# A change to a kernel

A Trainium2 kernel in raw Bass. Each change is traced through the code before it is run; then its result is given, and at the end why.

## The inputs

From the reference program:

~~~python
kernel_name = 'mk_metaformer_d4_conv_nhwc256_r4_afb31f'
~~~

The reference program's inputs, by name, type and shape:

~~~text
x: float32 [16, 16, 16, 64]
L0_conv_w1: float32 [64]
L0_conv_b1: float32 [1]
L0_conv_w2: float32 [64]
L0_conv_b2: float32 [1]
L0_conv_w3: float32 [64]
L0_conv_b3: float32 [1]
L0_ffn_attention_mask: float32 [8, 1, 1, 1024]
L0_ffn_wr: float32 [64, 1]
L0_ffn_br: float32 [1]
L0_ffn_w1: float32 [64, 256]
L0_ffn_b1: float32 [256]
L0_ffn_w2: float32 [256, 64]
L0_ffn_b2: float32 [64]
L1_conv_om_kernel: float32 [3, 3, 64, 27]
L1_conv_om_bias: float32 [27]
L1_conv_kernel: float32 [576, 64]
L1_conv_bias: float32 [64]
L1_ffn_gate_w: float32 [64, 8]
L1_ffn_gate_b: float32 [8]
L1_ffn_W1: float32 [8, 64, 128]
L1_ffn_b1: float32 [8, 128]
L1_ffn_W2: float32 [8, 128, 64]
L1_ffn_b2: float32 [8, 64]
L2_conv_W: float32 [64, 64]
L2_ffn_router_w: float32 [8, 64]
L2_ffn_w1: float32 [8, 64, 64]
L2_ffn_b1: float32 [8, 64]
L2_ffn_w2: float32 [8, 64, 64]
L2_ffn_b2: float32 [8, 64]
L3_conv_w: float32 [64, 64, 3, 3]
L3_conv_b: float32 [64]
L3_conv_u1: complex64 [64, 1, 1, 1]
L3_conv_u2: complex64 [1, 64, 1, 1]
L3_conv_u3: complex64 [1, 1, 3, 1]
L3_ffn_Wr: float32 [64, 8]
L3_ffn_br: float32 [8]
L3_ffn_ln_g: float32 [8, 64]
L3_ffn_ln_b: float32 [8, 64]
L3_ffn_W1: float32 [8, 64, 256]
L3_ffn_b1: float32 [8, 256]
L3_ffn_W2: float32 [8, 256, 64]
L3_ffn_b2: float32 [8, 64]
~~~

## The kernel

This version passes the check below. Parts that the changes do not touch are left out, as marked.

~~~python
from contextlib import ExitStack
import concourse.bass as bass
from concourse import mybir
F32 = mybir.dt.float32
F32R = mybir.dt.float32r
BF16 = mybir.dt.bfloat16
I32 = mybir.dt.int32
ALU = mybir.AluOpType
ACT = mybir.ActivationFunctionType
AX = mybir.AxisListType
P = 128
C = 64
IMG = 16
NT = 4
BLK = NT * P
PIX = IMG * IMG
E = 8
NB = 8
# ... lines 19 to 27 left out
MOE = {3: 8, 5: 4, 7: 16}
CHUNK0 = {1: 0, 3: 16, 5: 80, 7: 112}
MOE0 = {3: 0, 5: 8, 7: 16}
STEP0 = {0: 0, 1: 4, 2: 8, 4: 16}
BIAS_AT = {3: 3, 5: 1, 7: 7}
CREDIT = 2
def metaformer(nc, a, out):
    ctx = ExitStack()
    with ctx:
        def sb(name, shape, dt=F32):
            return ctx.enter_context(nc.sbuf_tensor(name, shape, dt))
        def sem(name):
            return ctx.enter_context(nc.semaphore(name))
        banks = ctx.enter_context(nc.psum_tensor("banks", [P, 8, 512], F32))
        bank = [banks[:, i, :] for i in range(8)]
        X = sb("X", [P, NB * NT, C])
        V = [sb(f"V{u}", [P, NT, C]) for u in range(2)]
        XN = sb("XN", [P, NT, C])
        VT = [sb(f"VT{u}", [C, BLK]) for u in range(2)]
        VS = [sb(f"VS{u}", [P, BLK], F32R) for u in range(2)]
        region = sb("region", [P, 2 * NT * TAPS * C])
        scratch = sb("scratch", [P, 4096])
        def view(t, start, dims):
            size = 1
            for d in dims:
                size *= d
            ap = t[:, start:start + size]
            if len(dims) == 2:
                return ap.rearrange("p (a b) -> p a b", a=dims[0])
            return ap.rearrange("p (a b c) -> p a b c", a=dims[0], b=dims[1])
        VP = [sb(f"VP{u}", [P, 2, IMG + 2, IMG + 2], F32R) for u in range(2)]
        yt = sb("yt", [P, PIX])
# ... lines 60 to 63 left out
        ident = sb("ident", [P, P])
        identb = sb("identb", [P, P], BF16)
        ones = sb("ones", [P, PIX])
        neghalf = sb("neghalf", [P, NT])
        euler = sb("euler", [P, NT * E])
        prio = sb("prio", [P, NT, E])
        before = sb("before", [P, 2, PIX])
# ... lines 71 to 81 left out
        x1 = sb("x1", [P, NT])
        hi1 = sb("hi1", [P, 2])
        lo1 = sb("lo1", [P, 2])
        phi = sb("phi", [P, NT])
# ... lines 86 to 92 stand in the diff
        egate = sb("egate", [P, NT])
        gate = sb("gate", [P, NT])
        junk = sb("junk", [P, PIX])
        W2b = sb("W2b", [P, 2, C])
        b1b = sb("b1b", [P, 2])
        b2b = sb("b2b", [1, C])
        wrow = sb("wrow", [P, BLK])
# ... lines 100 to 105 left out
        OMK = view(scratch, 0, (TAPS, 3 * TAPS))
        OMK_hi = sb("OMK_hi", [P, TAPS, 3 * TAPS], F32R)
        OMK_lo = sb("OMK_lo", [P, TAPS, 3 * TAPS], F32R)
        omb = sb("omb", [3 * TAPS, 1])
        omt = sb("omt", [3 * TAPS, BLK])
        KC = view(scratch, 256, (TAPS, C))
        KC_hi = sb("KC_hi", [P, TAPS * C], F32R)
        KC_lo = sb("KC_lo", [P, TAPS * C], F32R)
# ... lines 114 to 120 left out
        HT = sb("HT", [HAT, 2, 2, BLK], BF16)
        XR = sb("XR", [P, 3, BLK])
        S = view(scratch, 0, (3, 2, BLK))
        Z = [view(region, u * NT * TAPS * C, (NT, TAPS * C)) for u in range(2)]
        Wg = {3: sb("Wg3", [P, E]), 5: sb("Wg5", [P, E]), 7: sb("Wg7", [C, E])}
        bg = {3: sb("bg3", [P, E]), 7: sb("bg7", [P, E])}
        W1 = {1: view(region, 0, (2, P)), 3: view(region, 256, (E, P)), 5: view(region, 1280, (E // 2, P)),
              7: view(region, 1792, (2 * E, P))}
        W1_hi = {s: sb(f"W1_hi{s}", [P, W1[s].shape[1], P], F32R) for s in W1}
        W1_lo = {s: sb(f"W1_lo{s}", [P, W1[s].shape[1], P], F32R) for s in W1}
        W2 = {3: sb("W2_3", [P, E, C]), 5: sb("W2_5", [P, E // 2, 2 * C]), 7: sb("W2_7", [P, 2 * E, C])}
        b1 = {3: sb("b1_3", [P, E]), 5: sb("b1_5", [P, E // 2]), 7: sb("b1_7", [P, 2 * E])}
        b2 = {3: sb("b2_3", [E, C]), 5: sb("b2_5", [E, C]), 7: sb("b2_7", [E, C])}
        wgrow = sb("wgrow", [E, C])
        lng = sb("lng", [E, 2, C])
        lngT = sb("lngT", [P, 2, E])
        hid = view(scratch, 0, (4, BLK))
        lg = sb("lg", [P, NT, E])
        ex = sb("ex", [P, NT, E])
        mx = sb("mx", [P, NT])
        sc = sb("sc", [P, NT, E])
        oh1 = sb("oh1", [P, NT, E])
        oh2 = sb("oh2", [P, NT, E])
        l2 = sb("l2", [P, NT, E])
        zz = sb("zz", [P, NT])
        cw = [sb(f"cw{u}", [P, NT, E]) for u in range(2)]
        cwT = sb("cwT", [E, BLK])
        prod = view(scratch, 4 * BLK, (NT, E, C))
# ... lines 149 to 152 left out
        relu = [view(region, 2 * BLK * u, (2, BLK)) for u in range(2)]
        sim = [view(region, 2 * BLK * (2 + u), (2, BLK)) for u in range(2)]
        tval = [sb(f"tval{u}", [P, NT, C]) for u in range(2)]
        Ko = sb("Ko", [C, C, TAPS])
        Ki = sb("Ki", [C, TAPS, C])
        Ki_hi = sb("Ki_hi", [P, TAPS, C], F32R)
        Ki_lo = sb("Ki_lo", [P, TAPS, C], F32R)
        c6b = sb("c6b", [P, C])
        ct = sb("ct", [C, BLK])
# ... lines 162 to 179 left out
        nsq = sb("nsq", [P, 4])
        nrm = sb("nrm", [P, 4])
        half = sb("half", [P, 4])
        minus1 = sb("minus1", [P, 1])
# ... lines 184 to 189 stand in the diff
        pool_step = sem("pool_step")
        consts_ready = sem("consts_ready")
        setup_ready = sem("setup_ready")
        set_pe = sem("set_pe")
        set_vec = sem("set_vec")
# ... lines 195 to 198 left out
        vt_ready = sem("vt_ready")
# ... lines 200 to 257 left out
        x_v = a["x"].rearrange("b h w c -> (b h w) c").rearrange("(t p) c -> p t c", p=P)
        out_v = out.rearrange("b h w c -> (b h w) c").rearrange("(t p) c -> p t c", p=P)
        def row(ap):
            return ap.rearrange("(o n) -> o n", o=1)
        def col(ap):
# ... lines 263 to 274 stand in the diff
            (bg[3][:], bcast(a["L1_ffn_gate_b"], P)),
            (W2[3][:], a["L1_ffn_W2"].rearrange("e h c -> h e c")),
            (b1[3][:], a["L1_ffn_b1"].rearrange("e h -> h e")), (b2[3][:], a["L1_ffn_b2"]),
            (We[:], a["L2_conv_W"]),
            (wgrow[:], a["L2_ffn_router_w"]),
            (b1[5][0:C], a["L2_ffn_b1"].rearrange("(n v) h -> v h n", v=2)[0]),
            (b1[5][C:P], a["L2_ffn_b1"].rearrange("(n v) h -> v h n", v=2)[1]),
            (b2[5][:], a["L2_ffn_b2"]),
            (c6b[:], bcast(a["L3_conv_b"], P)),
            (Wg[7][:], a["L3_ffn_Wr"]), (bg[7][:], bcast(a["L3_ffn_br"], P)),
            (lng[:, 0, :], a["L3_ffn_ln_g"]), (lng[:, 1, :], a["L3_ffn_ln_b"]),
            (W2[7][:].rearrange("h (e j) c -> h e j c", j=2), a["L3_ffn_W2"].rearrange("e (j h) c -> h e j c", j=2)),
            (b1[7][:].rearrange("h (e j) -> h e j", j=2), a["L3_ffn_b1"].rearrange("e (j h) -> h e j", j=2)),
            (b2[7][:], a["L3_ffn_b2"]),
            (W2[5][0:C, :, 0:C], a["L2_ffn_w2"].rearrange("(n v) h c -> v h n c", v=2)[0]),
# ... lines 290 to 298 stand in the diff
                (Wg[3][rows], a["L1_ffn_gate_w"]),
                (W1[1][rows], a["L0_ffn_w1"].rearrange("c (n p) -> c n p", p=P)),
                (W1[3][rows], a["L1_ffn_W1"].rearrange("e c h -> c e h")),
                (W1[5][rows].rearrange("c n (v h) -> c (n v) h", v=2), a["L2_ffn_w1"].rearrange("e c h -> c e h")),
                (W1[7][rows].rearrange("c (e j) h -> c e (j h)", j=2), a["L3_ffn_W1"].rearrange("e c h -> c e h")),
            ]
        def trips(eng, s, body):
            with eng.Fori(0, NB // 2 - 1) as i:
                body(i, s, s, 0)
            body(NB // 2 - 1, s, s + 1, NB)
# ... lines 309 to 314 left out
        def pair(p):
            return banks[:, 2 + 2 * p:4 + 2 * p, :]
        def turned_hats(j):
# ... lines 318 to 324 stand in the diff
                sp.dma_start(dst, src).then_inc(w_loaded, 16)
            with sp.Fori(0, NB) as b:
                sp.wait_ge(block_done, b + (7 * NB + 1 + CREDIT))
                sp.dma_start(out_v[:, bass.ds(b * NT, NT), :], X[:, bass.ds(b * NT, NT), :]).then_inc(stored, 16)
            sp.wait_ge(stored, 16 * NB)
        @block.gpsimd
        def _(pool):
            steps = [0]
            def link(ins):
                steps[0] += 1
                ins.then_inc(pool_step, 1)
                pool.wait_ge(pool_step, steps[0])
# ... lines 337 to 344 left out
            pool.memset(ident[:], 0.0)
            link(pool.memset(spread[:], 0.0))
            link(pool.affine_select(out=ident[:], in_=ident[:], compare_op=ALU.not_equal, fill=1.0, base=0,
                                    pattern=[[-1, P]], channel_multiplier=1))
            link(pool.tensor_copy(identb[:], ident[:]))
            pool.memset(before[:], 1.0).then_inc(consts_ready, 1)
            pool.wait_ge(consts_ready, 1)
            link(pool.affine_select(out=before[:], in_=before[:], compare_op=ALU.is_gt, fill=0.0, base=0,
                                    pattern=[[P, 2], [-1, PIX]], channel_multiplier=1))
            link(pool.iota(prio[:], [[0, NT], [-1, E]], base=E, channel_multiplier=0,
# ... lines 355 to 373 left out
            pool.nop().then_inc(consts_ready, 1)
            def add(out, x, y):
                link(pool.tensor_tensor(out, x, y, ALU.add))
            def sub(out, x, y):
                link(pool.tensor_tensor(out, x, y, ALU.subtract))
            def mul(out, x, y):
                link(pool.tensor_tensor(out, x, y, ALU.mult))
# ... lines 381 to 398 left out
            def seg1(n):
# ... lines 400 to 416 left out
                pool.nop().then_inc(ch_req, 1)
            def times_q(t):
                for r2 in range(2):
                    ins = pool.tensor_tensor(cp[0:C, r2], t[:, r2:r2 + 1, :].to_broadcast([C, 2, TAPS]), qv[0:C], ALU.mult)
# ... lines 421 to 431 left out
            def seg2(n):
# ... lines 433 to 438 left out
                pool.nop().then_inc(ch_req, 1)
# ... lines 440 to 442 left out
            def inverse(j, norm, scale):
                if scale is None:
                    link(pool.tensor_scalar(factor(11), norm, 1e-12, None, ALU.add))
                else:
                    link(pool.tensor_scalar(factor(11), norm, scale, 1e-12, ALU.mult, ALU.add))
                link(pool.tensor_tensor(factor(j), factor(11), minus1[:], ALU.pow))
            def seg3(n):
# ... lines 450 to 463 left out
                pool.tensor_scalar(Mm[:].rearrange("p r k -> p (r k)"), msum[:, 0:2 * TAPS], factor(10), None, ALU.mult)
                pool.tensor_scalar(vc[:, 0], dc[:, 1, 0], factor(3), None, ALU.mult)
                pool.tensor_scalar(vc[:, 1], dc[:, 1, 1], factor(3), -1.0, ALU.mult, ALU.mult)
                link(pool.tensor_scalar(va[:], au[:], scl[0:C, 9:10], None, ALU.mult))
                pool.nop().then_inc(ch_req, 1)
                rewind()
# ... lines 470 to 476 stand in the diff
            pool.wait_ge(ch_act, 2)
            link(pool.tensor_copy(Mm[:].rearrange("p r k -> p (r k)"), msum[:, 0:2 * TAPS]))
            rewind()
            def sigma():
# ... lines 481 to 485 left out
                pool.tensor_tensor(invsig[:], factor(0), factor(1), ALU.mult).then_inc(sig_ready, 1)
            def prep(b, s):
                if s == 8:
                    return
                pool.wait_ge(var_ready, b + (NB * s + 1))
# ... lines 491 to 498 left out
            def body(i, s, s_next, wrap):
                for u in range(2):
                    step = None if s not in STEP0 else i * 2 + (STEP0[s] + u) if s == 2 else i + STEP0[s]
# ... lines 502 to 509 left out
                    if s in MOE and (u == 0 or not wrap):
# ... lines 511 to 516 left out
            for s in range(8):
                prep(1, s)
                if s in MOE:
# ... lines 520 to 524 left out
        def _(act):
            def copy_turned(dst, ready):
                for h in range(2):
                    ins = act.activation(dst.rearrange("c (m h n) -> c m h n", m=2, h=2)[:, :, h, :],
                                         bank[6][h * C:(h + 1) * C, 0:2 * P].rearrange("c (m n) -> c m n", m=2), ACT.Copy)
                ins.then_inc(ready, 1)
            def pad(b, s, u):
                act.wait_ge(vt_ready, b + (NB * s + 1))
                act.activation(VP[u][:, :, 1:IMG + 1, 1:IMG + 1],
                               VS[u][:].rearrange("c (m y x) -> c m y x", m=2, y=IMG), ACT.Copy).then_inc(vp_ready, 1)
            def prep(b, s, u, padded=True):
                act.wait_ge(v_turned, b + (NB * s + 1 + CREDIT))
# ... lines 537 to 544 left out
            def slot1(n):
                act.wait_ge(ch_pe, n * 3 + 3)
                act.activation(T1[:], bank[6][0:C, 256:256 + 2 * TAPS].rearrange("p (k r) -> p r k", r=2),
                               ACT.Copy).then_inc(ch_act, 1)
# ... lines 549 to 553 left out
            def slot3(n):
                act.wait_ge(ch_pe, n * 3 + 5)
                act.activation(msum[:], bank[6][:, 280:280 + 2 * TAPS + 4], ACT.Copy).then_inc(ch_act, 1)
# ... lines 557 to 613 left out
            def ht_out(g, slot, taps):
                act.wait_ge(ht_psum, g + 1)
                act.activation(HT[:, slot, 0:taps, :].rearrange("r k n -> r (k n)"),
                               bank[7][0:HAT, 0:taps * BLK // 2].bitcast(BF16), ACT.Copy).then_inc(ht_ready, 1)
# ... lines 618 to 637 left out
            def deform_stage(i, s, s_next, wrap):
                for u in range(2):
# ... lines 640 to 648 left out
                    slot1(b + STEP0[s])
# ... lines 650 to 671 left out
                    slot2(b + STEP0[s])
# ... lines 673 to 678 left out
                    slot3(b + STEP0[s])
# ... lines 680 to 685 left out
            def expert_stage(i, s, s_next, wrap):
                per = MOE[s]
                for u in range(2):
                    m = i * 2 + (MOE0[s] + u)
                    for c in range(per):
                        hidden(i, u, s, c, ACT.Gelu, b1[s][:, c:c + 1])
                        if c == 1:
                            act.wait_ge(cw_turned, m + 1)
                            act.activation(cwT[:], bank[6][0:E, :], ACT.Copy).then_inc(cwt_ready, 1)
                    prep_ahead(i, u, s, s_next, wrap)
            def similarities(m, u):
                for j in range(2):
                    act.wait_ge(e_psum, m + (j + 1))
                    act.activation(relu[u][:, j, :], bank[2 * u + j][:, :], ACT.Relu).then_inc(relu_ready, 1)
                act.wait_ge(relu_ready, m + 2)
                act.activation(sim[u].rearrange("p m n -> p (m n)"), relu[u].rearrange("p m n -> p (m n)"),
# ... lines 702 to 711 stand in the diff
                for u in range(2):
                    prep_ahead(i, u, s, s_next, wrap)
            act.preload_act_table(ACT.Exp)
            slot2(-1)
# ... lines 716 to 731 left out
                trips(act, s, stage)
        @block.tensor
        def _(pe):
            pe.sem_inc(v_turned, CREDIT)
# ... lines 736 to 753 stand in the diff
                ins.then_inc(ch_pe, 1)
            def contract(vec):
                m = bank[6][:, 280:280 + 2 * TAPS]
# ... lines 757 to 760 left out
            def slot1(n):
                pe.wait_ge(ch_req, n * 3 + 1)
                pe.matmul(bank[6][:, 276:277], ones[0:C, 0:P], ones[0:C, 0:1], start=True, stop=True)
                times(lambda k: Ko[:, :, k], va)
            def slot2(n):
# ... lines 766 to 768 left out
                times(lambda k: Ki[:, k, :], vb)
            def slot3(n):
                pe.wait_ge(ch_act, n * 3 + 4)
# ... lines 772 to 778 stand in the diff
            contract(va)
            pe.wait_ge(ch_act, 2)
            def turn_v(b, s, u):
                if s or not isinstance(b, int) or b:
                    pe.wait_ge(vt_ready, b + NB * s)
                if s == 7 and (not isinstance(b, int) or b):
                    pe.wait_ge(xt_ready, b)
                pe.wait_ge(v_ready, b + (NB * s + 1))
                for m in range(2):
                    ins = pe.transpose(bank[6][:, m * P:(m + 1) * P], V[u][:, 2 * m:2 * m + 2, :].rearrange("p t c -> p (t c)"),
                                       ident[:])
                ins.then_inc(v_turned, 1)
            def turn_xn(b, s, u):
                if s == 7:
                    pe.wait_ge(xn_ready, b + 1)
                    pe.wait_ge(vt_ready, b + (NB * s + 1))
                    for m in range(2):
                        ins = pe.transpose(bank[6][:, m * P:(m + 1) * P], XN[:, 2 * m:2 * m + 2, :].rearrange("p t c -> p (t c)"),
                                           ident[:])
# ... lines 798 to 817 left out
            def gate_start(s):
                pe.wait_ge(vt_ready, 1)
                gate_rows(0, 0)
                prep(1, s, 1)
            def gate_stage(i, s, s_next, wrap):
                for u in range(2):
                    b = i * 2 + u
                    pe.wait_ge(vt_ready, b + 2)
                    (slot1 if u == 0 else slot3)(i + STEP0[s])
# ... lines 827 to 829 left out
                    if u == 0:
                        slot2(i + STEP0[s])
                    pe.wait_ge(ch_act, i * 3 + (3 * STEP0[s] + 4 + u))
                    prep_ahead(prep, i, u, s, s_next, wrap)
            def topk_stage(i, s, s_next, wrap):
                for u in range(2):
                    b = i * 2 + u
                    pe.wait_ge(vt_ready, b + (NB * s + 1))
                    pe.wait_ge(block_done, b + (NB * s + 1))
                    exact(bank[2 + u][:, :], rep_hi[:, 2, :], rep_lo[:, 2, :], u).then_inc(b_row, 1)
                    for c in range(2):
                        pe.wait_ge(h_ready, i * 4 + (2 * u + c + 1))
                        exact(bank[c][:, :], W1_hi[1][:, c, :], W1_lo[1][:, c, :], u).then_inc(h_psum, 1)
                    pe.wait_ge(vt_ready, b + (NB * s + 2))
# ... lines 844 to 853 left out
                    pe.wait_ge(ch_act, i * 3 + (3 * STEP0[s] + 4 + u))
# ... lines 855 to 924 left out
            def deform_stage(i, s, s_next, wrap):
                for u in range(2):
# ... lines 927 to 960 left out
                    pe.wait_ge(block_done, b + (NB * s + CREDIT))
# ... lines 962 to 992 left out
                    pe.wait_ge(vt_ready, b + (NB * s + 3) if more else NB * s + NB + 1)
# ... lines 994 to 1032 left out
            def expert_stage(i, s, s_next, wrap):
                per = MOE[s]
                for u in range(2):
# ... lines 1036 to 1038 left out
                    if more:
                        pe.wait_ge(vt_ready, b + (NB * s + 2))
# ... lines 1041 to 1045 left out
                    def first(c):
                        n = i * (2 * per) + (CHUNK0[s] + u * per + c)
                        pe.wait_ge(h_ready, n + 1)
                        exact(bank[c % 2][:, :], W1_hi[s][:, c, :], W1_lo[s][:, c, :], u).then_inc(h_psum, 1)
                    def second(c):
# ... lines 1051 to 1053 left out
                        for t in range(NT):
                            if c == 0:
                                pe.wait_ge(y_used, i * (2 * NT) + (NT * (MOE0[s] + u) + t + 1))
                            tok = slice(t * P, (t + 1) * P)
# ... lines 1058 to 1062 left out
                    if s != 5:
                        pe.wait_ge(h_ready, i * (2 * per) + (CHUNK0[s] + u * per + 1))
                        for _ in range(4):
                            exact(bank[0][:, :], W1_hi[s][:, 0, :], W1_lo[s][:, 0, :], u)
                    first(0)
                    for c in range(per):
                        if c + 1 < per:
                            first(c + 1)
                        if c == 0:
                            pe.wait_ge(cw_ready, m + 1)
                            pe.wait_ge(xt_ready if s == 7 else vt_ready, b + (2 if s == 7 else NB * s + 2) if more
                                       else NB * (1 if s == 7 else s + 1) + (0 if s == 7 else 1))
                            for t in range(NT):
                                ins = pe.transpose(bank[6][0:E, t * P:(t + 1) * P], cw[u][:, t, :], ident[:])
# ... lines 1077 to 1088 left out
            def attention_products(u):
# ... lines 1090 to 1093 left out
                for t in range(NT):
                    m = t // 2
                    ins = pe.matmul(bank[2 * u + m][:, (t % 2) * PIX:(t % 2 + 1) * PIX], VT[u][:, t * P:(t + 1) * P],
                                    VT[u][:, m * PIX:(m + 1) * PIX], start=True, stop=True)
                    if t % 2:
                        ins.then_inc(e_psum, 1)
            def attention_start(s):
                attention_products(0)
                prep(1, s, 1)
# ... lines 1103 to 1115 stand in the diff
                    for t in range(NT):
                        m = t // 2
                        for j in range(2):
                            o = j * PIX + (t % 2) * P
# ... lines 1120 to 1122 left out
                    if u == 0:
                        slot2(i + STEP0[s])
                    pe.wait_ge(ch_act, i * 3 + (3 * STEP0[s] + 4 + u))
                    prep_ahead(prep, i, u, s, s_next, wrap)
            def conv_stage(i, s, s_next, wrap):
                for u in range(2):
                    b = i * 2 + u
                    pe.wait_ge(vp_ready, b + (NB + 1))
                    pe.wait_ge(block_done, b + (NB * s + 1))
                    for k in range(TAPS):
                        for j, kernel in enumerate((Ki_hi, Ki_lo)):
                            ins = pe.matmul(bank[4 + u][0:C, :], kernel[:, k, :], window(u, slice(0, 2), k),
# ... lines 1135 to 1137 left out
                    pe.wait_ge(yt_ready, b + (NB + 1))
                    pe.matmul(bank[2 + u][:, PIX:PIX + 1], ones[0:C, 0:P], ones[0:C, 0:1], start=True, stop=True)
                    for t in range(NT):
                        ins = pe.transpose(bank[2 + u][:, t * C:(t + 1) * C], ct[:, t * P:(t + 1) * P], ident[0:C, 0:C])
                    ins.then_inc(y_turned, 1)
            prep(0, 0, 0)
            for s, stage in enumerate((gate_stage, topk_stage, deform_stage, expert_stage, attention_stage,
                                       expert_stage, conv_stage, expert_stage)):
                if s:
                    pe.wait_ge(block_done, NB * s + CREDIT)
                if s == 2:
                    deform_start(s)
                elif s in MOE:
                    expert_start(s)
                elif s == 0:
                    gate_start(s)
# ... lines 1154 to 1159 stand in the diff
        def _(vec):
            steps = [0]
            def mark(ins):
                steps[0] += 1
                ins.then_inc(vec_step, 1)
            def settle():
                vec.wait_ge(vec_step, steps[0])
            def link(ins):
                mark(ins)
                settle()
            def rewind():
                if steps[0]:
                    settle()
                vec.sem_clear(vec_step)
                steps[0] = 0
            vec.sem_inc(block_done, CREDIT)
            vec.sem_inc(h_ready, CREDIT)
            vec.sem_inc(y_used, NT)
# ... lines 1178 to 1184 stand in the diff
                mark(vec.tensor_tensor(rep_lo[:, j, :], w, rep_hi[:, j, :].bitcast(F32), ALU.subtract))
            mark(vec.tensor_scalar(prow_i[:, 0:1], pint[:], 4, None, ALU.logical_shift_right))
            link(vec.tensor_scalar(prow_i[:, 1:2], pint[:], IMG - 1, None, ALU.bitwise_and))
            link(vec.tensor_copy(prow[:], prow_i[:]))
            for j in range(2):
                mark(vec.tensor_scalar(grid[:, j], grid[:, j], prow[:, j:j + 1], None, ALU.add))
# ... lines 1191 to 1224 stand in the diff
                settle()
                for t in range(NT):
                    mark(vec.bn_aggr(moments[:, t, :], stats[:, t, :]))
                settle()
                vec.tensor_scalar(vareps[:], moments[:, :, 1], eps, None, ALU.add).then_inc(ready, 1)
            def prep_stats(b, s):
                if s == 0:
                    vec.wait_ge(x_loaded, b * 16 + 16)
                stats_of(lambda t: X[:, bass.ds(b * NT + t, 1), :].rearrange("p o c -> p (o c)"), EPS_OF[s], var_ready)
            def prep_norm(b, s, u):
                vec.wait_ge(rstd_ready, b + (NB * s + 1))
                vec.wait_ge(v_turned, b + (NB * s + 1))
                for t in range(NT):
                    ins = vec.tensor_scalar(V[u][:, t, :], X[:, bass.ds(b * NT + t, 1), :].rearrange("p o c -> p (o c)"),
                                            moments[:, t, 0:1], rstd[:, t:t + 1], ALU.subtract, ALU.mult)
                ins.then_inc(v_ready, 1)
                if s == 7:
                    vec.wait_ge(v_ready, b + (NB * s + 1))
                    stats_of(lambda t: V[u][:, t, :], EPS_T, var2_ready)
                    vec.wait_ge(rstd2_ready, b + 1)
                    if not isinstance(b, int) or b:
                        vec.wait_ge(xn_turned, b)
                    for t in range(NT):
                        ins = vec.tensor_scalar(XN[:, t, :], V[u][:, t, :], moments[:, t, 0:1], rstd[:, t:t + 1],
                                                ALU.subtract, ALU.mult)
                    ins.then_inc(xn_ready, 1)
            def prep_split(b, s, u):
                if s in SPLIT0:
                    vec.wait_ge(hi_ready, b + (SPLIT0[s] + 1))
                    for h in range(2):
                        part = [VS[u][j * C:(j + 1) * C].rearrange("c (m h n) -> c m h n", m=2, h=2)[:, :, h, :] for j in range(2)]
                        v = bank[6][h * C:(h + 1) * C, 0:2 * P].rearrange("c (m n) -> c m n", m=2)
                        ins = vec.tensor_tensor(part[1], v, part[0].bitcast(F32), ALU.subtract)
                    ins.then_inc(xt_ready if s == 7 else vt_ready, 1)
# ... lines 1259 to 1269 left out
            def xblock(b):
                return X[:, bass.ds(b * NT, NT), :]
            def gate_stage(i, s, s_next, wrap):
                for u in range(2):
                    b = i * 2 + u
                    rows = bank[2 * u][:, :].rearrange("p (m n) -> p m n", m=2)
                    vec.wait_ge(a_rows, b + 1)
                    mark(vec.tensor_reduce(rowmax[:], rows, AX.X, ALU.max))
                    mark(vec.tensor_reduce(rowmin[:], rows, AX.X, ALU.min))
                    mark(vec.tensor_scalar(x1[:], bank[4 + u][:, 0:NT], gbias[:, 1:2], None, ALU.add))
                    settle()
                    mark(vec.tensor_scalar(hi1[:], rowmax[:], gbias[:, 0:1], None, ALU.add))
                    mark(vec.tensor_scalar(lo1[:], rowmin[:], gbias[:, 0:1], None, ALU.add))
                    mark(vec.tensor_scalar(xb1[:], x1[:], gbias[:, 0:1], None, ALU.mult))
                    settle()
                    for m in range(2):
                        mark(vec.tensor_scalar(phi[:, 2 * m:2 * m + 2], x1[:, 2 * m:2 * m + 2], hi1[:, m:m + 1], None, ALU.mult))
                        mark(vec.tensor_scalar(plo[:, 2 * m:2 * m + 2], x1[:, 2 * m:2 * m + 2], lo1[:, m:m + 1], None, ALU.mult))
                    settle()
                    link(vec.tensor_tensor(phi[:], phi[:], plo[:], ALU.max))
                    vec.tensor_tensor(ebias[:], xb1[:], phi[:], ALU.subtract).then_inc(a_bias, 1)
                    ahead(prep_stats, i, u, s, s_next, wrap)
                    vec.wait_ge(a_exp, b + 1)
                    for t in range(NT):
                        m = t // 2
                        mark(vec.scalar_tensor_tensor(junk[:], bank[2 * u + 1][:, m * PIX:(m + 1) * PIX], gbias[:, 2:3],
                                                      Ex[:, t, :], ALU.add, ALU.mult, accum_out=num[:, t:t + 1]))
                        settle()
                    link(vec.reciprocal(den[:], den[:]))
                    vec.tensor_tensor(feats[:], num[:], den[:], ALU.mult).then_inc(a_feat, 1)
# ... lines 1300 to 1310 left out
            def topk_stage(i, s, s_next, wrap):
                for u in range(2):
# ... lines 1313 to 1341 left out
                    vec.wait_ge(block_done, b + (NB * s + 1 + CREDIT))
            def hats_distances(b):
# ... lines 1344 to 1350 left out
                vec.nop().then_inc(dist_ready, 1)
                link(vec.tensor_scalar(mask[:], emask[:], 1.0, 0.5, ALU.add, ALU.mult))
                mark(vec.reciprocal(mask[:], mask[:]))
            def hats_masked(b):
# ... lines 1355 to 1359 left out
                vec.nop().then_inc(hat_ready, 1)
            def hats_rest(g, v):
# ... lines 1362 to 1366 left out
                vec.nop().then_inc(hat_ready, 1)
# ... lines 1368 to 1373 left out
            def products(n, k, p):
# ... lines 1375 to 1378 left out
                vec.tensor_tensor(S[:, k % 3], pair(p), xr, ALU.mult).then_inc(s_ready, 1)
# ... lines 1380 to 1389 left out
            def deform_stage(i, s, s_next, wrap):
                for u in range(2):
# ... lines 1392 to 1422 left out
                    vec.tensor_scalar(yt[:], bank[1][:, 0:PIX], kcb[:], None, ALU.add).then_inc(yt_ready, 1)
# ... lines 1424 to 1427 left out
                    vec.wait_ge(block_done, b + (NB * s + 1 + CREDIT))
            def wide(ap):
                return ap.rearrange("p (t o) -> p t o", o=1).to_broadcast([P, NT, E])
            def choose(m, s):
# ... lines 1432 to 1439 left out
                vec.nop().then_inc(lg_ready, 1)
# ... lines 1441 to 1450 left out
            def weigh(m, s, u):
# ... lines 1452 to 1461 left out
                vec.nop().then_inc(cw_ready, 1)
# ... lines 1463 to 1469 left out
            def expert_stage(i, s, s_next, wrap):
                per = MOE[s]
                for u in range(2):
# ... lines 1473 to 1484 left out
                    vec.nop().then_inc(b2_used, 1)
# ... lines 1486 to 1489 left out
                    for t in range(NT):
                        mark(vec.tensor_tensor(prod[:, t], bank[2 + t][:, :].rearrange("p (e c) -> p e c", e=E),
                                               cw[u][:, t, :].rearrange("p (e o) -> p e o", o=1).to_broadcast([P, E, C]), ALU.mult))
                        settle()
                        vec.sem_inc(y_used, 1)
                    for t in range(NT):
                        mark(vec.tensor_reduce(summed[:, t, :], prod[:, t].rearrange("p e c -> p c e"), AX.X, ALU.add))
                    settle()
                    vec.tensor_tensor(xblock(b), XV[:], summed[:], ALU.add).then_inc(block_done, 1)
                    rewind()
                    vec.wait_ge(block_done, b + (NB * s + 1 + CREDIT))
            def attention_values(b, u):
                link(vec.tensor_tensor(tmp[:], V[u][:], V[u][:], ALU.mult))
                link(vec.tensor_reduce(ssq[:], tmp[:], AX.X, ALU.add))
# ... lines 1504 to 1506 left out
                vec.tensor_tensor(tval[u][:], bank[7][:, 256:512].rearrange("p (t c) -> p t c", t=NT), scale_of(u),
                                  ALU.mult).then_inc(tval_ready, 1)
            def scale_of(u):
                return inv2[u][:].rearrange("p (t o) -> p t o", o=1).to_broadcast([P, NT, C])
            def attention_stage(i, s, s_next, wrap):
                for u in range(2):
# ... lines 1513 to 1518 left out
                    link(vec.tensor_tensor(tmp[:], bank[4 + u][:, 0:256].rearrange("p (t c) -> p t c", t=NT), scale_of(u), ALU.mult))
                    vec.tensor_tensor(xblock(b), xblock(b), tmp[:], ALU.add).then_inc(block_done, 1)
                    ahead(prep_split, i, u, s, s_next, wrap)
                    rewind()
                    vec.wait_ge(block_done, b + (NB * s + 1 + CREDIT))
            def conv_stage(i, s, s_next, wrap):
                for u in range(2):
# ... lines 1526 to 1531 left out
                    vec.wait_ge(y_ready, b + (NB + 1))
                    vec.tensor_copy(ct[:], bank[4 + u][0:C, :]).then_inc(yt_ready, 1)
                    vec.wait_ge(sig_ready, 1)
                    vec.wait_ge(y_turned, b + (NB + 1))
                    vec.scalar_tensor_tensor(xblock(b), bank[2 + u][:, 0:PIX].rearrange("p (t c) -> p t c", t=NT),
                                             invsig[:, 0:1], tmp[:], ALU.mult, ALU.add).then_inc(block_done, 1)
                    rewind()
                    vec.wait_ge(block_done, b + (NB * s + 1 + CREDIT))
# ... lines 1540 to 1542 left out
            rewind()
            for s, stage in enumerate((gate_stage, topk_stage, deform_stage, expert_stage, attention_stage,
                                       expert_stage, conv_stage, expert_stage)):
                if s == 2:
                    deform_start(s)
# ... lines 1548 to 1553 stand in the diff
                    if s == 4:
                        attention_values(0, 0)
                    rewind()
                trips(vec, s, stage)
_SPLIT = {"L3_conv_u1": "u1", "L3_conv_u2": "u2", "L3_conv_u3": "u3"}
_UNUSED = ("L0_ffn_attention_mask",)
def kernel(**inputs):
# ... lines 1561 to 1566 left out
    for name, value in inputs.items():
# ... lines 1568 to 1570 left out
        if name in _SPLIT:
            name = _SPLIT[name]
            v = v.reshape(-1).view(_np.float32).reshape(-1, 2)
# ... lines 1574 to 1579 left out
~~~

## The check

Each version is built for the chip and then run in the instruction-level simulator with its race detector on. The run must end, and the outputs must be finite and agree with the reference within bounds. A version can fail by a data race, a semaphore race, a deadlock, NaN or inf, wrong values, a read of memory that it has not written, or a refusal by the build. The simulator fills memory that was never written with NaN and refuses most reads of bytes that still belong to an earlier tile.

## Change 1, to the kernel above

~~~diff
--- before.py
+++ after.py
@@ -86,7 +86,7 @@
         plo = sb("plo", [P, NT])
         xb1 = sb("xb1", [P, NT])
         ebias = sb("ebias", [P, NT])
-        Ex = view(region, 0, (NT, PIX))
+        Ex = view(scratch, 4 * BLK, (NT, PIX))
         den = sb("den", [P, NT])
         num = sb("num", [P, NT])
         feats = sb("feats", [P, NT])
@@ -184,6 +184,7 @@
         scl = sb("scl", [P, 12])
         invsig = sb("invsig", [P, 1])
         x_loaded = sem("x_loaded")
+        first_loaded = sem("first_loaded")
         w_loaded = sem("w_loaded")
         w2_zeroed = sem("w2_zeroed")
         vec_step = sem("vec_step")
@@ -263,12 +264,14 @@
             return ap.rearrange("(n o) -> n o", o=1)
         def bcast(ap, n):
             return row(ap).to_broadcast([n, ap.shape[0]])
-        loads = [
+        first_loads = [
             (gbias[:, 0:1], bcast(a["L0_conv_b1"], P)), (gbias[:, 1:2], bcast(a["L0_conv_b2"], P)),
             (gbias[:, 2:3], bcast(a["L0_conv_b3"], P)), (gbias[:, 3:4], bcast(a["L0_ffn_br"], P)),
             (Ko[:], a["L3_conv_w"].rearrange("o i h w -> o i (h w)")),
             (va[:], a["u1"]), (vb[:], a["u2"]),
             (ubc[:].rearrange("p h r -> p (h r)"), bcast(a["u3"].rearrange("h r -> (h r)"), P)),
+        ]
+        loads = [
             (W2b[:], a["L0_ffn_w2"].rearrange("(n p) c -> p n c", p=P)),
             (b1b[:], a["L0_ffn_b1"].rearrange("(n p) -> p n", p=P)), (b2b[:], row(a["L0_ffn_b2"])),
             (omb[:], col(a["L1_conv_om_bias"])),
@@ -290,9 +293,11 @@
             (W2[5][C:P, :, C:2 * C], a["L2_ffn_w2"].rearrange("(n v) h c -> v h n c", v=2)[1]),
         ]
         for rows in (slice(0, C), slice(C, P)):
-            loads += [
+            first_loads += [
                 (gcol[rows, 0:1], col(a["L0_conv_w1"])), (gcol[rows, 1:2], col(a["L0_conv_w2"])),
                 (gcol[rows, 2:3], col(a["L0_conv_w3"])), (gcol[rows, 3:4], a["L0_ffn_wr"]),
+            ]
+            loads += [
                 (OMK[rows], a["L1_conv_om_kernel"].rearrange("h w c f -> c (h w) f")),
                 (KC[rows], a["L1_conv_kernel"].rearrange("(k c) f -> c k f", c=C)),
                 (kcb[rows], col(a["L1_conv_bias"])),
@@ -318,7 +323,11 @@
             return bank[7][0:HAT, j * BLK // 2:(j + 1) * BLK // 2].bitcast(BF16)
         @block.sync
         def _(sp):
-            for b in range(NB):
+            for b in range(2):
+                sp.dma_start(X[:, NT * b:NT * b + NT, :], x_v[:, NT * b:NT * b + NT, :]).then_inc(x_loaded, 16)
+            for dst, src in first_loads:
+                sp.dma_start(dst, src).then_inc(first_loaded, 16)
+            for b in range(2, NB):
                 sp.dma_start(X[:, NT * b:NT * b + NT, :], x_v[:, NT * b:NT * b + NT, :]).then_inc(x_loaded, 16)
             sp.wait_ge(w2_zeroed, 1)
             for dst, src in loads:
@@ -470,7 +479,7 @@
             def rewind():
                 pool.sem_clear(pool_step)
                 steps[0] = 0
-            pool.wait_ge(w_loaded, 16 * len(loads))
+            pool.wait_ge(first_loaded, 16 * len(first_loads))
             link(pool.tensor_scalar(vb[:, 1:2], vb[:, 1:2], -1.0, None, ALU.mult))
             link(pool.tensor_copy(vc[:], ubc[:].rearrange("p h r -> p r h")))
             pool.nop().then_inc(ch_req, 1)
@@ -702,10 +711,12 @@
                                ACT.Square).then_inc(sim_ready, 1)
             def attention_stage(i, s, s_next, wrap):
                 for u in range(2):
+                    if u == 1:
+                        slot3(i + STEP0[s])
                     if u == 0 or not wrap:
                         similarities(i * 4 + 2 * (u + 1), 1 - u)
-                    (slot1 if u == 0 else slot3)(i + STEP0[s])
                     if u == 0:
+                        slot1(i + STEP0[s])
                         slot2(i + STEP0[s])
                     prep_ahead(i, u, s, s_next, wrap)
             def conv_stage(i, s, s_next, wrap):
@@ -736,18 +747,22 @@
             pe.sem_inc(l2_done, 4)
             pe.sem_inc(s_used, 3)
             pe.wait_ge(consts_ready, 2)
-            pe.wait_ge(w_loaded, 16 * len(loads))
+            pe.wait_ge(first_loaded, 16 * len(first_loads))
             for k in range(TAPS):
                 ins = pe.transpose(bank[k // 8][0:C, (k % 8) * C:(k % 8 + 1) * C], Ko[:, :, k], ident[0:C, 0:C])
-            pe.transpose(bank[2][0:C, 0:E], wgrow[:], ident[0:E, 0:E])
-            for j in range(2):
-                ins = pe.transpose(bank[2][0:C, E * (j + 1):E * (j + 2)], lng[:, j, :], ident[0:E, 0:E])
             ins.then_inc(set_pe, 1)
-            pe.wait_ge(set_vec, 1)
-            for c in range(MOE[7]):
-                ins = pe.matmul(bank[3][:, c:c + 1], W1[7][0:C, c, :], lngT[0:C, 1, c // 2:c // 2 + 1],
-                                start=True, stop=True)
-            ins.then_inc(set_pe, 1)
+            def later_weights():
+                pe.wait_ge(w_loaded, 16 * len(loads))
+                pe.transpose(bank[2][0:C, 0:E], wgrow[:], ident[0:E, 0:E])
+                for j in range(2):
+                    ins = pe.transpose(bank[2][0:C, E * (j + 1):E * (j + 2)], lng[:, j, :], ident[0:E, 0:E])
+                ins.then_inc(set_pe, 1)
+                pe.wait_ge(set_vec, 2)
+                for c in range(MOE[7]):
+                    ins = pe.matmul(bank[3][:, c:c + 1], W1[7][0:C, c, :], lngT[0:C, 1, c // 2:c // 2 + 1],
+                                    start=True, stop=True)
+                ins.then_inc(set_pe, 1)
+                pe.wait_ge(set_vec, 3)
             def times(weights, vec):
                 for k in range(TAPS):
                     ins = pe.matmul(bank[6][0:C, 256 + 2 * k:258 + 2 * k], weights(k), vec[:], start=True, stop=True)
@@ -772,7 +787,7 @@
                 pe.wait_ge(ch_req, n * 3 + 3)
                 pe.matmul(bank[6][:, 300:302], ones[0:C, 0:P], asq[:], start=True, stop=True)
                 contract(au)
-            pe.wait_ge(set_vec, 2)
+            pe.wait_ge(set_vec, 1)
             pe.wait_ge(ch_req, 1)
             times(lambda k: Ki[:, k, :], vb)
             pe.wait_ge(ch_act, 1)
@@ -1103,13 +1118,17 @@
             def attention_stage(i, s, s_next, wrap):
                 for u in range(2):
                     b = i * 2 + u
+                    if u == 1:
+                        pe.wait_ge(vt_ready, b + (NB * s + 2))
+                        slot3(i + STEP0[s])
                     if u == 0 or not wrap:
                         pe.wait_ge(vt_ready, b + (NB * s + 2))
                         pe.wait_ge(tval_ready, b + 1)
                         pe.wait_ge(relu_ready, i * 4 + (2 * u + 2))
                         attention_products(1 - u)
-                    pe.wait_ge(vt_ready, b + (NB * s + 2))
-                    (slot1 if u == 0 else slot3)(i + STEP0[s])
+                    if u == 0:
+                        pe.wait_ge(vt_ready, b + (NB * s + 2))
+                        slot1(i + STEP0[s])
                     pe.wait_ge(block_done, b + (NB * s + 1))
                     pe.wait_ge(sim_ready, b + 1)
                     pe.wait_ge(tval_ready, b + 1)
@@ -1154,6 +1173,8 @@
                 elif s == 4:
                     attention_start(s)
                 else:
+                    if s == 1:
+                        later_weights()
                     prep(1, s, 1)
                 trips(pe, s, stage)
         @block.vector
@@ -1178,7 +1199,7 @@
             vec.sem_inc(b2_used, 1)
             vec.sem_inc(s_ready, 3)
             vec.wait_ge(consts_ready, 2)
-            vec.wait_ge(w_loaded, 16 * len(loads))
+            vec.wait_ge(first_loaded, 16 * len(first_loads))
             for j, k in enumerate((0, 2, 3)):
                 w = gcol[:, k:k + 1].to_broadcast([P, P])
                 link(vec.tensor_copy(rep_hi[:, j, :], w))
@@ -1191,34 +1212,40 @@
             vec.wait_ge(set_pe, 1)
             mark(vec.tensor_copy(Ki[:, 0:8, :].rearrange("i k o -> i (k o)"), bank[0][0:C, :]))
             mark(vec.tensor_copy(Ki[:, 8, :], bank[1][0:C, 0:C]))
-            for rows in (slice(0, C), slice(C, P)):
-                mark(vec.tensor_copy(Wg[5][rows], bank[2][0:C, 0:E]))
-                mark(vec.tensor_copy(lngT[rows], bank[2][0:C, E:3 * E].rearrange("c (j e) -> c j e", j=2)))
             settle()
             vec.nop().then_inc(set_vec, 1)
-            for s in (1, 3, 5):
-                mark(vec.tensor_copy(W1_hi[s][:], W1[s]))
-            for rows in (slice(0, C), slice(C, P)):
-                mark(vec.tensor_copy(Ki_hi[rows], Ki[:]))
-            mark(vec.tensor_copy(OMK_hi[:], OMK))
-            mark(vec.tensor_copy(KC_hi[:], KC.rearrange("p k f -> p (k f)")))
-            settle()
-            for rows in (slice(0, C), slice(C, P)):
-                mark(vec.tensor_tensor(Ki_lo[rows], Ki[:], Ki_hi[0:C].bitcast(F32), ALU.subtract))
-            mark(vec.tensor_tensor(OMK_lo[:], OMK, OMK_hi[:].bitcast(F32), ALU.subtract))
-            mark(vec.tensor_tensor(KC_lo[:], KC.rearrange("p k f -> p (k f)"), KC_hi[:].bitcast(F32), ALU.subtract))
-            for s in (1, 3, 5):
-                mark(vec.tensor_tensor(W1_lo[s][:], W1[s], W1_hi[s][:].bitcast(F32), ALU.subtract))
-            vec.wait_ge(set_pe, 2)
-            mark(vec.tensor_tensor(b1[7][:], b1[7][:], bank[3][:, 0:MOE[7]], ALU.add))
-            for e in range(E):
-                w = W1[7][:, 2 * e:2 * e + 2, :]
-                mark(vec.tensor_scalar(w, w, lngT[:, 0, e:e + 1], None, ALU.mult))
-            settle()
-            link(vec.tensor_copy(W1_hi[7][:], W1[7]))
-            link(vec.tensor_tensor(W1_lo[7][:], W1[7], W1_hi[7][:].bitcast(F32), ALU.subtract))
-            vec.nop().then_inc(set_vec, 1)
             rewind()
+            def later_weights():
+                vec.wait_ge(w_loaded, 16 * len(loads))
+                for s in (1, 3, 5):
+                    mark(vec.tensor_copy(W1_hi[s][:], W1[s]))
+                for rows in (slice(0, C), slice(C, P)):
+                    mark(vec.tensor_copy(Ki_hi[rows], Ki[:]))
+                mark(vec.tensor_copy(OMK_hi[:], OMK))
+                mark(vec.tensor_copy(KC_hi[:], KC.rearrange("p k f -> p (k f)")))
+                settle()
+                for s in (1, 3, 5):
+                    mark(vec.tensor_tensor(W1_lo[s][:], W1[s], W1_hi[s][:].bitcast(F32), ALU.subtract))
+                for rows in (slice(0, C), slice(C, P)):
+                    mark(vec.tensor_tensor(Ki_lo[rows], Ki[:], Ki_hi[0:C].bitcast(F32), ALU.subtract))
+                mark(vec.tensor_tensor(OMK_lo[:], OMK, OMK_hi[:].bitcast(F32), ALU.subtract))
+                mark(vec.tensor_tensor(KC_lo[:], KC.rearrange("p k f -> p (k f)"), KC_hi[:].bitcast(F32), ALU.subtract))
+                vec.wait_ge(set_pe, 2)
+                for rows in (slice(0, C), slice(C, P)):
+                    mark(vec.tensor_copy(Wg[5][rows], bank[2][0:C, 0:E]))
+                    mark(vec.tensor_copy(lngT[rows], bank[2][0:C, E:3 * E].rearrange("c (j e) -> c j e", j=2)))
+                settle()
+                vec.nop().then_inc(set_vec, 1)
+                vec.wait_ge(set_pe, 3)
+                mark(vec.tensor_tensor(b1[7][:], b1[7][:], bank[3][:, 0:MOE[7]], ALU.add))
+                for e in range(E):
+                    w = W1[7][:, 2 * e:2 * e + 2, :]
+                    mark(vec.tensor_scalar(w, w, lngT[:, 0, e:e + 1], None, ALU.mult))
+                settle()
+                link(vec.tensor_copy(W1_hi[7][:], W1[7]))
+                link(vec.tensor_tensor(W1_lo[7][:], W1[7], W1_hi[7][:].bitcast(F32), ALU.subtract))
+                vec.nop().then_inc(set_vec, 1)
+                rewind()
             def stats_of(src, eps, ready):
                 for t in range(NT):
                     mark(vec.bn_stats(stats[:, t, :], src(t)))
@@ -1548,6 +1575,8 @@
                 elif s in MOE:
                     expert_start(s)
                 else:
+                    if s == 1:
+                        later_weights()
                     prep_stats(1, s)
                     prep_norm(1, s, 1)
                     prep_split(1, s, 1)
~~~

### Trace

Step 1, the diff in order.
- `Ex` moves from `region` 0..1024 to `scratch` 2048..3072.
- New semaphore `first_loaded`.
- The load list splits: `first_loads` gets 8 entries plus 4 per `rows`, 16 in all; the rest stays in `loads`.
- The sync queue issues X 0 and 1, `first_loads`, X 2..7, then the `w2_zeroed` wait and `loads`.
- Pool waits on `first_loaded`.
- ACT attention: at u=1, `slot3` goes before `similarities`.
- PE setup: the `wgrow`, `lng` and `lngT` work (banks 2, 3) moves into `later_weights`; `set_pe` and `set_vec` are renumbered; the setup wait is now `set_vec` 1.
- PE attention: `slot3` goes first at u=1.
- PE calls `later_weights` at s=1.
- Vector: waits on `first_loaded`, gets an early `rewind()`, and calls its own `later_weights` at s=1.

Step 2, `Ex` bytes. `view(scratch, 4 * BLK, (NT, PIX))` covers elements 2048..3071 of 4096. `OMK` takes 0..242 and `KC` 256..831, so the late DMAs miss it. `hid` is 0..2047, `S` is 0..3071 and `prod` is 2048..4095; these serve stages 1, 2 and the expert stages. Vector's last read of `Ex` in block 7 precedes that block's end-of-stage `block_done`. The new place is disjoint from everything printed that is live in stage 0.

Step 3, `region` in stage 0. The W1 loads fill 0..3839 (1792 + 16*128 = 3840) while stage 0 runs. Printed tenants are `Z` (stage 2) and `relu`, `sim` (stage 4). With `Ex` gone, no printed tenant of stage 0 remains. Views on omitted lines are not visible.

Step 4, does stage 0 need anything still in `loads`? It uses `gbias[:, 0:3]`, `gcol` columns, and the chain's `Ko`, `va`, `vb`, `ubc`; all are in `first_loads`. `gcol[:, 3]`, needed by `rep_hi[:, 2]`, is there too. `W2b`, `b1b`, `b2b` belong to the FFN of stage 1. Vector, PE and Pool each wait 16*16 = 256, the total of that semaphore, so a partial count cannot pass.

Step 5, is skipping `w2_zeroed` harmful to `first_loads`? That wait guards the memset its name gives to W2. The first destinations are `gbias`, `Ko`, `va`, `vb`, `ubc` and `gcol`, none a W2. Pool's other memsets are partly left out. On `x_loaded`, X DMAs still issue in ascending order, and `b * 16 + 16` keeps its meaning with the same sharing as before.

Step 6, setup handshake. PE transposes nine taps: k=0..7 into bank 0, k=8 into bank 1, then `set_pe` 1. Vector waits 1, copies both into `Ki`, settles, then `set_vec` 1. PE waits 1 before `times(lambda k: Ki[:, k, :], vb)` and before later work in banks 0 and 1. Vector's `rewind()` follows a settled count, so the clear meets no pending increment.

Step 7, can the stage 1 handshake lock? PE first waits `block_done` at 8 + 2 = 10, reached when vector finishes block 7 of stage 0. PE waits `w_loaded` in full, transposes to bank 2, and `set_pe` becomes 2. Vector meanwhile waits `w_loaded`, splits, waits `set_pe` 2, copies `Wg[5]` and `lngT`, settles, and `set_vec` becomes 2. PE waits 2, runs sixteen columns into bank 3, and `set_pe` becomes 3. Vector waits 3, adds bank 3 into `b1[7]`, scales and splits `W1[7]`, and `set_vec` becomes 3. PE waits 3, then does `prep(1, s, 1)`. Vector's own `prep_stats(1, s)` also comes afterwards, and the prep of block 0 was done in stage 0's last trip. Every wait has its increment upstream.

Step 8, banks 2 and 3 at that moment. In gate u=1 vector reads `bank[2 * u]` and `bank[2 * u + 1]`, which are 2 and 3. Its last read precedes the `block_done` that PE waited for; ACT's read ends by `a_exp`, which vector waited on. The Trainium skill's PSUM page makes access by two engines to the same bank and quadrant at once an error; here PE writes bank 3 while vector's reads of bank 2 are already settled.

Step 9, the late sources against stage 1 writers. Could ACT's `hid` (0..2047) overwrite `OMK` before vector splits it? ACT's `hidden` is fed by `exact(...).then_inc(h_psum, 1)`, which PE issues after `set_vec` 3, and that follows all reads of `OMK` and `KC`. W1 in `region` is protected likewise. Biases such as `b1b` are reached by ACT only through PE, which waited `w_loaded`.

Step 10, attention reorder. For i=0, u=1, b=1, s=4, PE waits `vt_ready` 35, the prep of block 2 issued at u=0; so bank 6 has been drained before `slot3` writes columns 280 and up. In the last trip b=7 gives 41, block 0 of stage 5, prepped at u=0; the old code had that wait too. ACT's u=0 order `slot1`, `slot2`, `prep_ahead` is kept, and ACT then does `slot3`, as PE does; `similarities` waits on `e_psum`, which PE produces after its `slot3`. The orders agree on both queues.

Step 11, Pool's half of `slot3`. `ch_req` 3n+3 comes from `seg2`, after ACT's `slot2` at u=0. Could Pool hold it behind a `var_ready` that vector gives only after `attention_products(0)`? Pool's body and vector's attention lines 1513-1518 are left out. The gate stage already runs `slot3` right after `vt_ready` at u=1 with that same Pool body, which shows an early `slot3` request is servable in at least that stage. This stays open but unsupported as a fault.

Step 12, counters. `vec_step` in `later_weights` ends with `rewind()`, which settles and clears; the following prep counts from 0 and is rewound before `trips`. In `later_weights`, the copies of `lngT` settle before `set_vec` 2, and the hi parts settle before the lo subtraction reads them. `W1_hi[7]` is linked before `W1_lo[7]`.

Step 13, weighing. No printed line yields a race, a stuck wait or a missing operand. The riskiest new access is the late read of `OMK`, `KC` and W1 from shared buffers at stage 1, closed by PE's `pe.wait_ge(set_vec, 3)`. The leading residual risk is a cycle through Pool in attention, then an unseen tenant of `region`. The forecast is that the version passes.

Verdict before the run: it passes the check (chance of passing: 75 in 100).

### Result

The version failed with a semaphore race.

~~~text
SemaphoreRace: DVE (I-9609) waits for semaphore $100 x_loaded >= 48, which can be met by SP (I-70) (incremented it to 48) and also by SP (I-75) (incremented it to 128): on hardware the wait may pass after either.
~~~

## Trying a fix

DVE's wait is `prep_stats` of block 2: `x_loaded` >= 2 * 16 + 16 = 48. SP's I-70, the load of X 2, brings the total to 48; I-75, the load of X 7, brings it to 128. X 2 to X 7 are issued without waits, so parts of later transfers can fill 48 before X 2 has landed. Before the change, vector first waited for all of `w_loaded`, issued behind every X load on the same queue and in part on the same 16 SDMA engines, and here that wait covered them. `for b in range(2, NB):` now stands behind `first_loads`, and vector waits only for `first_loaded`. Step 5 checked only issue order. A repair must order each later increment after those the wait counts. SP can do that; distinct semaphores do not suit the register `b`, and moving X 2 to X 7 forward gives up the split.

~~~diff
--- before.py
+++ after.py
@@ -329,4 +329,5 @@
                 sp.dma_start(dst, src).then_inc(first_loaded, 16)
             for b in range(2, NB):
+                sp.wait_ge(x_loaded, 16 * b)
                 sp.dma_start(X[:, NT * b:NT * b + NT, :], x_v[:, NT * b:NT * b + NT, :]).then_inc(x_loaded, 16)
             sp.wait_ge(w2_zeroed, 1)
~~~

X 2 is issued only at 32 and X 7 only at 112, so 48 can be reached only with X 2 complete, and likewise up to 128. X 0 and X 1 stay covered by `first_loaded` behind them. SP waits only for its own earlier transfers, so no cycle arises. `loads` starts later, which only `later_weights` needs. The remaining risk is a second fault in left-out lines: a `region` tenant or Pool's part of the attention order. Chance of passing: 77 in 100.

The patched version passed the check.

The run confirms that the wait before each later X load removes the race, a cure; it was not run on a chip. The patch gives up overlap among those six loads. Three phrases go too far: "must order each later increment after those the wait counts" (an increment ordered after the wait itself is safe too), "gives up the split" (`first_loads` and `loads` would stay apart), and "only `later_weights` needs" (its waits also cover `b1b` and other weights used afterwards).

## Why change 1 failed

By the Trainium skill's DMA page, an intermediate count of a semaphore that DMAs in flight share does not tell which one landed. A chip could be affected too: engine increments of later blocks can fill the count while part of block 2 is still missing, so the statistics may read stale X (not run).

The trace in hindsight. Step 5 went wrong: "`b * 16 + 16` keeps its meaning with the same sharing as before." It took ascending issue order for completion order and did not ask which wait had made that sharing safe.

Step 4 had the right test, that a whole total cannot be met in part (16 * 16 = 256), but applied it only to `first_loaded`. Step 13's "No printed line yields a race" is false for the same reason.

The open point of step 11, a cycle through Pool in attention, is not what the message reports; the patched version leaves the attention order alone and passed. The handshake values of step 7 and the 35 and 41 of step 10 recount correctly.

To carry over. When a change lets an engine start before a late, complete DMA wait, list every smaller wait which that wait had covered. A wait for part of the total of a semaphore shared by DMAs in flight is then unsafe, unless another wait still covers the increments that it counts, or each later increment is ordered after the wait or after the increments that it counts.
